# A change to a kernel

A Trainium2 kernel in Tile for eight cores. Each change is traced through the code before it is run; then its result is given, and at the end why.

## The inputs

From the reference program:

~~~python
kernel_name = 'mk_seq_postln_d1_jaxref_r2_810fc7'
_drawn_inputs = setup_float32
def setup_float32(seed: int=0):
    np.random.seed(seed)
    _w = jnp.asarray
    def _L0_attn_setup():
        import jax, jax.numpy as jnp
        import numpy as np
        NUM_HEADS = 16
        key = jax.random.key(0)
        kx, kq, kk, kv = jax.random.split(key, 4)
        N, S, D = (2, 2048, 512)
        scale = 1.0 / np.sqrt(D)
        x = jax.random.normal(kx, (N, S, D), dtype=jnp.float32)
        Wq = jax.random.normal(kq, (D, D), dtype=jnp.float32) * scale
        Wk = jax.random.normal(kk, (D, D), dtype=jnp.float32) * scale
        Wv = jax.random.normal(kv, (D, D), dtype=jnp.float32) * scale
        return {'x': x, 'Wq': Wq, 'Wk': Wk, 'Wv': Wv}
    _L0_attn_in = _L0_attn_setup()
    def _L0_ffn_setup():
        import jax, jax.numpy as jnp
        import numpy as np
        MAX_VAL = 100.0
        key = jax.random.key(0)
        k1, k2, k3 = jax.random.split(key, 3)
        B, S, D_IN, D_OUT = (4, 4096, 512, 512)
        x = jax.random.normal(k1, (B, S, D_IN), dtype=jnp.float32)
        weights = jax.random.normal(k2, (D_OUT, D_IN), dtype=jnp.float32)
        scale = jnp.ones((D_OUT,), dtype=jnp.float32)
        bias = jax.random.normal(k3, (D_OUT,), dtype=jnp.float32)
        return {'x': x, 'weights': weights, 'scale': scale, 'bias': bias}
    _L0_ffn_in = _L0_ffn_setup()
    _d = {'L0_attn_x': _L0_attn_in['x'], 'L0_attn_Wq': _L0_attn_in['Wq'], 'L0_attn_Wk': _L0_attn_in['Wk'], 'L0_attn_Wv': _L0_attn_in['Wv'], 'L0_ffn_weights': _L0_ffn_in['weights'], 'L0_ffn_scale': _L0_ffn_in['scale'], 'L0_ffn_bias': _L0_ffn_in['bias']}
    _x0 = _d['L0_attn_x']
    _d['L0_attn_x'] = jax.random.normal(jax.random.fold_in(jax.random.key(0), 1), (4, 2048, 512), dtype=_x0.dtype)
    del _x0
    return _d
def setup_float32(seed=0):
    import zlib
    import numpy as np
    out = dict(_drawn_inputs(seed))
    spreads = {'L0_ffn_scale': (1.0, 0.2)}
    factors = {}
    for name, (base, spread) in spreads.items():
        noise = np.random.default_rng([zlib.crc32(name.encode()), seed]).standard_normal(out[name].shape)
        drawn = base * np.exp(spread * noise) if base else spread * noise
        out[name] = jnp.asarray(drawn.astype(out[name].dtype))
    for name, factor in factors.items():
        out[name] = (out[name] * factor).astype(out[name].dtype)
    return out
def setup_inputs():
    return {k: jnp.asarray(v).astype(jnp.bfloat16) for k, v in setup_float32(0).items()}
~~~

## The kernel

This version passes the check below.

~~~python
from concourse import mybir, bass
from concourse.libnrt import PhysicalAddress, get_dma_mask_from_physical, logical_to_physical_core_id
N_CORES = 8
BLOCKS = [(0, 0, 512), (0, 512, 256), (0, 768, 256), (1, 0, 256), (1, 256, 256), (1, 512, 256),
          (2, 0, 256), (2, 256, 256), (3, 0, 256), (3, 256, 256), (2, 512, 256), (3, 512, 256),
          (1, 768, 256), (2, 768, 128), (3, 768, 128), (2, 896, 128), (3, 896, 128)]
RING = 24
SW = 15
DIRECT = 12
def input_shard_spec():
    return {}
def kernel(tc, ins, outs):
    nc = tc.nc
    bf = mybir.dt.bfloat16
    f32 = mybir.dt.float32
    ACT = mybir.ActivationFunctionType
    ALU = mybir.AluOpType
    ET = mybir.EngineType
    PSUM = bass.MemoryType.PSUM
    x = ins["L0_attn_x"]
    Wq, Wk, Wv = ins["L0_attn_Wq"], ins["L0_attn_Wk"], ins["L0_attn_Wv"]
    Wf, fs, fb = ins["L0_ffn_weights"], ins["L0_ffn_scale"], ins["L0_ffn_bias"]
    out = outs[0]
    out_rows = out[:, :, :].rearrange("n s d -> (n s) d").rearrange("(r t p) d -> t p r d", r=8, p=128)
    of = out[:, :, :].rearrange("n s d -> (n s) d")
    scale = 1.0 / (32.0 ** 0.5)
    xf = x[:, :, :].rearrange("n s d -> (n s) d")
    pid = nc.sync.partition_id()
    own = nc.sync.snap(pid * 1024)
    oth = nc.sync.snap((pid // 2) * 2048 + ((pid + 1) % 2) * 1024)
    import contextlib
    with contextlib.ExitStack() as es:
        ces = es.enter_context(contextlib.ExitStack())
        const = es.enter_context(tc.tile_pool(name="const", bufs=1))
        work = es.enter_context(tc.tile_pool(name="work", bufs=3))
        psA = es.enter_context(tc.tile_pool(name="psA", bufs=1, space=PSUM))
        p1s = contextlib.ExitStack()
        psB = {"w": 2}
        psO = es.enter_context(tc.tile_pool(name="psO", bufs=1, space=PSUM))
        psB["p"] = p1s.enter_context(tc.tile_pool(name="psB1", bufs=1, space=PSUM))
        Wqk = const.tile([128, 8, 512], bf, name="Wqk")
        WqT, WkT = Wqk[:, 0:4, :], Wqk[:, 4:8, :]
        WvT = const.tile([128, 4, 512], bf, name="WvT")
        WfT = const.tile([128, 4, 512], bf, name="WfT")
        xTs = [const.tile([128, 8, 512], bf, name=f"xT{j}") for j in range(2)]
        xT = [xTs[j // 2][:, 4 * (j % 2):4 * (j % 2) + 4, :] for j in range(4)]
        KT = const.tile([128, 4, 2048], bf, name="KT")
        QT = const.tile([128, 4, 1024], bf, name="QT")
        V = const.tile([128, 16, 512], bf, name="V")
        ring = const.tile([128, RING, 512], bf, name="ring")
        xr = const.tile([128, 8, 512], bf, name="xr")
        w0 = [ring[:, 16 + i, :] for i in range(3)]
        scb = const.tile([128, 512], bf, name="scb")
        brow = const.tile([128, 512], bf, name="brow")
        orow = const.tile([128, 128], bf, name="orow")
        ident = const.tile([128, 128], bf, name="ident")
        sel = const.tile([128, 4], bf, name="sel")
        ones = const.tile([128, 32], bf, name="ones")
        rall = const.tile([128, 128], f32, name="rall")
        mhalf = const.tile([128, 4], f32, name="mhalf")
        epst = const.tile([128, 1], f32, name="epst")
        nc.scalar.preload_act_table_set("natural_log_exp_and_others")
        nc.sync.dma_start(out=w0[0], in_=Wk[0:128, :])
        nc.sync.dma_start(out=w0[1], in_=Wq[0:128, :])
        nc.sync.dma_start(out=xr[:, 0:4, :], in_=xf[bass.ds(own, 512), :].rearrange("(t p) d -> p t d", p=128))
        nc.sync.dma_start(out=w0[2], in_=Wv[0:128, :])
        def load_wT(dst, src, r0, r1):
            for c in range(4):
                nc.sync.dma_start_transpose(dst[:, c, r0:r1], src[r0:r1, c * 128:(c + 1) * 128])
        def load_xT(ck):
            base = own if ck < 2 else oth
            for c in range(4):
                nc.sync.dma_start_transpose(xT[ck][:, c, :],
                                            xf[bass.ds(base + (ck % 2) * 512, 512), c * 128:(c + 1) * 128])
        load_xT(1)
        load_xT(2)
        load_xT(3)
        load_wT(WqT, Wq, 128, 512)
        load_wT(WkT, Wk, 128, 512)
        load_wT(WvT, Wv, 128, 512)
        load_wT(WfT, Wf, 0, 512)
        nc.sync.dma_start(out=xr[:, 4:8, :], in_=xf[bass.ds(own + 512, 512), :].rearrange("(t p) d -> p t d", p=128))
        warm = const.tile([128, 256], bf, name="warm")
        nc.vector.memset(warm[:], 0.0)
        nc.gpsimd.memset(ident[:], 0.0)
        nc.gpsimd.affine_select(out=ident[:], in_=ident[:], compare_op=ALU.not_equal, fill=1.0,
                                base=0, pattern=[[-1, 128]], channel_multiplier=1)
        nc.vector.memset(ones[:], 1.0)
        nc.vector.memset(mhalf[:], -0.5)
        nc.vector.memset(epst[:], 1e-5)
        nc.gpsimd.memset(sel[:], 0.0)
        nc.gpsimd.affine_select(out=sel[:], in_=sel[:], compare_op=ALU.not_equal, fill=1.0,
                                base=0, pattern=[[-32, 4]], channel_multiplier=1)
        nc.vector.memset(brow[:], 0.0)
        nc.vector.memset(orow[:], 0.0)
        nc.vector.memset(orow[0:1, :], 1.0)
        nc.gpsimd.dma_start(out=brow[0:1, :], in_=fb[:].rearrange("(a d) -> a d", a=1))
        nc.gpsimd.dma_start(out=scb[:], in_=fs[:].rearrange("(a d) -> a d", a=1).to_broadcast([128, 512]))
        late = []
        def later(fn):
            late.append(fn)
        def run_late():
            while late:
                late.pop(0)()
        late2 = []
        def later2(fn):
            late2.append(fn)
        def run_late2():
            run_late()
            while late2:
                late2.pop(0)()
        def misc(shape=(128, 512)):
            run_late()
            return psO.tile(list(shape), f32, name="misc", tag="misc")
        def proj_K(g, ck, ps=None):
            p = ps if ps is not None else misc()
            for c in range(4):
                nc.tensor.matmul(p[:, :], lhsT=WkT[:, c, g * 128:(g + 1) * 128], rhs=xT[ck][:, c, :],
                                 start=(c == 0), stop=(c == 3))
            later(lambda: nc.vector.tensor_copy(KT[:, g, ck * 512:(ck + 1) * 512], p[:, :]))
        def proj_Q(g, j, act=False, ps=None):
            p = ps if ps is not None else misc()
            for c in range(4):
                nc.tensor.matmul(p[:, :], lhsT=WqT[:, c, g * 128:(g + 1) * 128], rhs=xT[j][:, c, :],
                                 start=(c == 0), stop=(c == 3))
            if act:
                nc.scalar.copy(QT[:, g, j * 512:(j + 1) * 512], p[:, :])
            else:
                later(lambda: nc.vector.tensor_copy(QT[:, g, j * 512:(j + 1) * 512], p[:, :]))
        def proj_V(g, ck, ps=None):
            p = (misc() if ps is None else ps)[:, :].rearrange("p (a b) -> p a b", a=4)
            for i in range(4):
                for c in range(4):
                    nc.tensor.matmul(p[:, i, :], lhsT=xT[ck][:, c, i * 128:(i + 1) * 128],
                                     rhs=WvT[:, c, g * 128:(g + 1) * 128],
                                     start=(c == 0), stop=(c == 3), skip_group_check=True)
            later(lambda: nc.vector.tensor_copy(V[:, ck * 4:(ck + 1) * 4, g * 128:(g + 1) * 128], p))
        def prep_ffn(c):
            t = work.tile([128, 512], bf, name="wsgn", tag="wsgn")
            nc.vector.tensor_scalar(t[:], WfT[:, c, :], scalar1=0.0, scalar2=2.0, op0=ALU.is_ge, op1=ALU.mult)
            nc.vector.scalar_tensor_tensor(WfT[:, c, :], t[:], -1.0, scb[:], op0=ALU.add, op1=ALU.mult)
        units = []
        ustart = []
        for bi, (g, q0, qn) in enumerate(BLOCKS):
            m = 512 // qn
            ustart.append(len(units))
            for kg in range(16 // m):
                for h in range(4):
                    units.append((bi, g, kg, h, q0, qn, m))
        ustart.append(len(units))
        n_units = len(units)
        chunks = []
        s = 0
        while s < n_units:
            for sz in (3, 2 if len(chunks) < 2 * SW else 3):
                e = min(s + sz, n_units)
                chunks.append((s, e))
                s = e
        uit = {}
        for ci, (a, b) in enumerate(chunks):
            for u in range(a, b):
                uit[u] = ci // 2
        S_tiles = {}
        pvt = {}
        def emit_S(ci):
            s, e = chunks[ci]
            if s == e:
                return
            t = bank(ci % 2)
            S_tiles[ci] = t
            mm = max(units[u][6] for u in range(s, e))
            for k in range(mm):
                for u in range(s, e):
                    bi, g, kg, h, q0, qn, m = units[u]
                    if k >= m:
                        continue
                    kt = kg * m + k
                    nc.tensor.matmul(t[:, u - s, k * qn:(k + 1) * qn],
                                     lhsT=KT[32 * h:32 * h + 32, g, kt * 128:(kt + 1) * 128],
                                     rhs=QT[32 * h:32 * h + 32, g, q0:q0 + qn],
                                     start=True, stop=True, skip_group_check=True)
        def emit_exp(ci):
            s, e = chunks[ci]
            t = S_tiles.pop(ci, None)
            a = s
            while a < e:
                b = min(e, (a // RING + 1) * RING)
                nc.scalar.activation(ring[:, a % RING:a % RING + (b - a), :], t[:, a - s:b - s, :], ACT.Exp, scale=scale)
                a = b
        def emit_PV(s, e):
            for u in range(s, e):
                bi, g, kg, h, q0, qn, m = units[u]
                if kg == 0 and h == 0:
                    acc = psO.tile([128, 512], f32, name="acc", tag="acc")
                    if qn == 512:
                        pvt[bi] = (acc[:, :], psB["p"].tile([128, 512], f32, name="sm", tag="sm")[:, :])
                    else:
                        pvt[bi] = (acc[:, 0:256], acc[:, 256:512])
            mm = max(units[u][6] for u in range(s, e))
            for k in range(mm):
                for u in range(s, e):
                    bi, g, kg, h, q0, qn, m = units[u]
                    if k >= m:
                        continue
                    kt = kg * m + k
                    pv = pvt[bi][0]
                    nc.tensor.matmul(pv[32 * h:32 * h + 32, 0:qn],
                                     lhsT=V[:, kt, g * 128 + h * 32:g * 128 + h * 32 + 32],
                                     rhs=ring[:, u % RING, k * qn:(k + 1) * qn],
                                     start=(kt == 0), stop=(kt == 15), skip_group_check=True)
        def emit_add(o):
            bi, g, kg, h, q0, qn, m = units[o * 8]
            r0 = (o * 8) % RING
            if bi >= DIRECT:
                return None
            pa = work.tile([128, 2048], bf, name="pa", tag="pa", bufs=2)
            if m == 1:
                nc.vector.tensor_tensor(pa[:].rearrange("p (a b) -> p a b", a=4), ring[:, r0:r0 + 4, :],
                                        ring[:, r0 + 4:r0 + 8, :], op=ALU.add)
            else:
                nc.vector.tensor_tensor(pa[:].rearrange("p (a b) -> p a b", a=8), ring[:, r0:r0 + 8, 0:256],
                                        ring[:, r0:r0 + 8, 256:512], op=ALU.add)
            return pa
        def emit_sum(o, pa):
            bi, g, kg, h, q0, qn, m = units[o * 8]
            sm = pvt[bi][1]
            n_o = (16 // m) * 4 // 8
            oo = o - ustart[bi] // 8
            if pa is None:
                todo = []
                for a in range(2):
                    for k in range(m):
                        todo.append([ring[:, (o * 8 + a * 4 + hh) % RING, k * qn:(k + 1) * qn] for hh in range(4)])
            elif m == 1:
                todo = [[pa[:, hh * 512:(hh + 1) * 512] for hh in range(4)]]
            else:
                parts = 256 // qn
                todo = []
                for a in range(2):
                    for k in range(parts):
                        todo.append([pa[:, (a * 4 + hh) * 256 + k * qn:(a * 4 + hh) * 256 + (k + 1) * qn] for hh in range(4)])
            for i, row in enumerate(todo):
                for hh in range(4):
                    nc.tensor.matmul(sm[32 * hh:32 * hh + 32, 0:qn], lhsT=ones[:], rhs=row[hh],
                                     start=(qn == 512 and oo == 0 and i == 0),
                                     stop=(oo == n_o - 1 and i == len(todo) - 1),
                                     skip_group_check=True)
        def group_evac(bi, g, q0, qn, act=False):
            pv, sm = pvt.pop(bi)
            aT = work.tile([128, 512], bf, name="aT", tag="aT", bufs=2)
            sT = work.tile([128, 512], bf, name="sT", tag="sT", bufs=2)
            nc.vector.tensor_scalar(sT[:, 0:qn], sm[:, 0:qn], scalar1=1e38, scalar2=None, op0=ALU.min)
            if act:
                nc.scalar.copy(aT[:, 0:qn], pv[:, 0:qn])
            else:
                nc.vector.tensor_copy(aT[:, 0:qn], pv[:, 0:qn])
            return aT, sT
        def rows_sum(bi, qn, sT, p):
            nt = qn // 128
            for t in range(nt):
                nc.tensor.matmul(p[:, t * 4:t * 4 + 4], lhsT=sT[:, t * 128:(t + 1) * 128], rhs=sel[:], start=True, stop=True,
                                 skip_group_check=True)
            rc0 = sum(b[2] // 32 for b in BLOCKS[:bi])
            rc = rall[:, rc0:rc0 + nt * 4].rearrange("p (t h) -> p t h", t=nt)
            later(lambda: nc.vector.reciprocal(rc, p[:, 0:nt * 4].rearrange("p (t h) -> p t h", t=nt)))
            return rc
        def rows_val(bi, g, q0, qn, aT, rc, p):
            nt = qn // 128
            for t in range(nt):
                nc.tensor.matmul(p[:, t * 128:(t + 1) * 128], lhsT=aT[:, t * 128:(t + 1) * 128], rhs=ident[:], start=True,
                                 stop=True, skip_group_check=True)
            t0 = q0 // 128
            def fin():
                an = work.tile([128, 4, 128], f32, name="an", tag="an", bufs=2)
                nc.vector.tensor_tensor(an[:, 0:nt, :].rearrange("p t (h e) -> p t h e", h=4),
                                        p[:, 0:nt * 128].rearrange("p (t h e) -> p t h e", t=nt, h=4),
                                        rc.unsqueeze(3).to_broadcast([128, nt, 4, 32]), op=ALU.mult)
                eng = nc.vector if bi > DIRECT else nc.gpsimd
                eng.tensor_tensor(out=xr[:, t0:t0 + nt, g * 128:(g + 1) * 128], in0=an[:, 0:nt, :],
                                  in1=xr[:, t0:t0 + nt, g * 128:(g + 1) * 128], op=ALU.add)
            later(fin)
        def ln_stats(src, tag, act=False):
            nt = len(src)
            mv = work.tile([128, 4, 2], f32, name="mv" + tag, tag="mv" + tag)
            for t in range(nt):
                st = work.tile([128, 6], f32, name="st", tag="st")
                nc.vector.bn_stats(st[:], src[t])
                nc.vector.bn_aggr(mv[:, t, :], st[:])
            rs = work.tile([128, 4], f32, name="rs" + tag, tag="rs" + tag)
            if act:
                lv = work.tile([128, 4], f32, name="lv" + tag, tag="lv" + tag)
                nc.scalar.activation(lv[:, 0:nt], mv[:, 0:nt, 1], ACT.Ln, bias=epst[:, 0:1])
                nc.scalar.activation(rs[:, 0:nt], lv[:, 0:nt], ACT.Exp, scale=-0.5)
                return mv, rs
            nc.gpsimd.tensor_scalar(rs[:, 0:nt], mv[:, 0:nt, 1], scalar1=1e-5, scalar2=None, op0=ALU.add)
            nc.gpsimd.tensor_tensor(out=rs[:, 0:nt], in0=rs[:, 0:nt], in1=mhalf[:, 0:nt], op=ALU.pow)
            return mv, rs
        def ln_apply(dst, src, mv, rs, t, eng):
            eng.tensor_scalar(dst, src, scalar1=mv[:, t, 0:1], scalar2=rs[:, t:t + 1],
                                    op0=ALU.subtract, op1=ALU.mult)
        evs = [xTs[0], xTs[1], Wqk] + [const.tile([128, 8, 514 if t == 4 else 512], bf, name=f"ev{t}") for t in range(5)]
        for e in evs[3:]:
            nc.gpsimd.memset(e[:], 0.0)
        evs = [evs[3], evs[4], evs[5], evs[6], evs[0], evs[1], evs[2], evs[7]]
        hb = {}
        hT = {}
        h2 = {}
        l1 = {}
        l2 = {}
        def ln1_stats(t, act=False):
            l1[t] = ln_stats([xr[:, t, :]], "a", act)
        def ln1_apply(t, eng):
            hb[t] = work.tile([128, 512], bf, name="hb", tag="hb", bufs=4)
            ln_apply(hb[t][:], xr[:, t, :], *l1.pop(t), 0, eng)
        def h_tr(t, alloc=misc, act=False):
            p = alloc((128, 4, 128))
            for c in range(4):
                nc.tensor.matmul(p[:, c, :], lhsT=hb[t][:, c * 128:(c + 1) * 128], rhs=ident[:], start=True, stop=True,
                                 skip_group_check=True)
            hT[t] = work.tile([128, 4, 128], bf, name="hT", tag="hT", bufs=2)
            if act:
                nc.scalar.copy(hT[t][:], p[:, :, :])
            else:
                later(lambda: nc.vector.tensor_copy(hT[t][:], p[:, :, :]))
        def ffn(t, alloc=misc, eng=None):
            p = alloc((128, 512))
            nc.tensor.matmul(p[:, :], lhsT=orow[:], rhs=brow[:], start=True, stop=False)
            for c in range(4):
                nc.tensor.matmul(p[:, :], lhsT=hT[t][:, c, :], rhs=WfT[:, c, :], start=False, stop=(c == 3))
            def fin():
                y = work.tile([128, 512], f32, name="y", tag="y", bufs=2)
                nc.vector.tensor_scalar(y[:], p[:, :], scalar1=100.0, scalar2=-100.0, op0=ALU.min, op1=ALU.max)
                h2[t] = work.tile([128, 512], f32, name="h2", tag="h2", bufs=3)
                (eng or nc.gpsimd).tensor_tensor(out=h2[t][:], in0=y[:], in1=hb[t][:], op=ALU.add)
            later(fin)
        def ln2_stats(t, act=False):
            l2[t] = ln_stats([h2[t][:]], "b", act)
        ccs = {}
        guard = {}
        def open_cc():
            cm = tc.collective(replica_groups=[list(range(8))], shared_outs=[e[:] for e in evs], sems=8)
            ccs["cc"] = ces.enter_context(cm)
        def check_range():
            fo = work.tile([128, 514], bf, name="fo7", tag="fo7", bufs=1)
            mx = work.tile([128, 2], f32, name="mx", tag="mx", bufs=1)
            nc.vector.tensor_reduce(mx[:, 0:1], rall[:], axis=mybir.AxisListType.X, op=ALU.max)
            nc.vector.tensor_reduce(mx[:, 1:2], rall[:], axis=mybir.AxisListType.X, op=ALU.min)
            nc.vector.tensor_scalar(mx[:, 1:2], mx[:, 1:2], scalar1=1e-30, scalar2=None, op0=ALU.is_lt)
            nc.vector.scalar_tensor_tensor(fo[:, 512:513], mx[:, 0:1], 1e20, mx[:, 1:2], op0=ALU.is_gt, op1=ALU.max)
            nc.vector.tensor_copy(fo[:, 513:514], fo[:, 512:513])
            guard["fo"] = fo
        def send(t, eng):
            cc = ccs["cc"]
            last = t == 7
            fo = guard["fo"] if last else work.tile([128, 512], bf, name="fo", tag="fo", bufs=3)
            ln_apply(fo[:, 0:512], h2[t][:], *l2.pop(t), 0, eng)
            for arm in tc.SwitchCoreId([ET.Pool]):
                rank = arm.logical % 8
                home = arm.logical - rank
                phys = [logical_to_physical_core_id(home + r, arm.node_id_4, trn_type="TRN2") for r in range(8)]
                masks = [get_dma_mask_from_physical(p, phys[0]) for p in phys]
                pa = PhysicalAddress.from_phys(phys[0], node_id=arm.node_id_4)
                cc.remote_dma(evs[t][:, rank, :], fo[:], remote_sem=cc.sems[t], pid=pa.pnc, routing_id=pa.rid,
                              dma_engine_mask=masks[rank])
                if rank == 0:
                    cc.wait_inc(cc.sems[t], sum(bin(m).count("1") for m in masks), acquire=[evs[t][:]])
            nc.sync.dma_start(out=out_rows[t], in_=evs[t][:, :, 0:512])
        fill = []
        chains = []
        STAGES = [
            (0, 1, lambda t: later2(lambda: ln1_stats(t))),
            (0, 2, lambda t: later2(lambda: ln1_apply(t, nc.vector))),
            (2, 1, lambda t: h_tr(t)),
            (1, 2, lambda t: ffn(t)),
            (0, 1, lambda t: later2(lambda: ln2_stats(t))),
            (0, 1, lambda t: later2(lambda: send(t, nc.vector))),
        ]
        def at(it, fn, kind=1):
            fill.append((it, len(fill), fn, kind))
        def run_fill(it, slot):
            fill.sort(key=lambda z: (z[0], z[1]))
            free = [1]
            def ok(kind):
                if kind == 0:
                    return slot == 1
                if free[0] and (slot == 1 or kind == 2):
                    free[0] = 0
                    return True
                return False
            todo, keep = [], []
            for f in fill:
                (todo if f[0] <= it and ok(f[3]) else keep).append(f)
            fill[:] = keep
            for f in todo:
                f[2]()
            for ch in list(chains):
                due, t, k = ch
                kind, gap, fn = STAGES[k]
                if due > it or not ok(kind):
                    continue
                fn(t)
                ch[0], ch[2] = it + (1 if t == 6 else gap), k + 1
                if ch[2] == len(STAGES):
                    chains.remove(ch)
        def bank(i):
            if i == 0:
                return psA.tile([128, 3, 512], f32, name="SA", tag="SA")
            return psB["p"].tile([128, psB["w"], 512], f32, name="SB", tag="SB")
        with tc.manual_schedule(engines={ET.PE, ET.Activation, ET.DVE}):
            def po(tag):
                return psO.tile([128, 512], f32, name=tag, tag=tag)
            def sm1():
                return psB["p"].tile([128, 512], f32, name="sm", tag="sm")
            wm = po("misc")
            for i in range(14):
                nc.tensor.matmul(wm[:, 0:256], lhsT=warm[:, 0:128], rhs=warm[:, 0:256], start=True, stop=True,
                                 skip_group_check=True)
            def tr4(ps, srcs):
                for i, sr in enumerate(srcs):
                    nc.tensor.matmul(ps[:, i * 128:(i + 1) * 128], lhsT=sr, rhs=ident[:],
                                     start=True, stop=True, skip_group_check=True)
            def as4(ps):
                return ps.rearrange("p (c d) -> p c d", c=4)
            p = po("acc")
            tr4(p, [w0[0][:, c * 128:(c + 1) * 128] for c in range(4)])
            nc.vector.tensor_copy(WkT[:, :, 0:128], as4(p[:]))
            p = sm1()
            tr4(p, [w0[1][:, c * 128:(c + 1) * 128] for c in range(4)])
            nc.scalar.copy(WqT[:, :, 0:128], as4(p[:]))
            spots = [bank(0)[:, 0, :], bank(1)[:, 0, :], po("misc"), po("acc")]
            for c in range(4):
                tr4(spots[c], [xr[:, t, c * 128:(c + 1) * 128] for t in range(4)])
                if c % 2 == 0:
                    nc.vector.tensor_copy(xT[0][:, c, :], spots[c][:, :])
                else:
                    nc.scalar.copy(xT[0][:, c, :], spots[c][:, :])
            proj_K(0, 0, ps=sm1())
            run_late()
            proj_Q(0, 0, act=True, ps=bank(1)[:, 0, :])
            def wv0():
                m0 = po("acc")
                tr4(m0, [w0[2][:, c * 128:(c + 1) * 128] for c in range(4)])
                nc.vector.tensor_copy(WvT[:, :, 0:128], as4(m0[:]))
            at(0, lambda: (wv0(), proj_K(0, 1)))
            for i, fn in enumerate([lambda: proj_V(0, 0, sm1()), lambda: proj_V(0, 1), lambda: proj_K(0, 2),
                                    lambda: proj_V(0, 2), lambda: proj_K(0, 3), lambda: proj_V(0, 3),
                                    lambda: proj_Q(0, 1)]):
                at([1, 3, 4, 6, 7, 9, 11][i], fn)
            first = {1: 3, 2: 6, 3: 8}
            second = {1: 5, 2: 10, 3: 11}
            it_cc = uit[ustart[10]] + 2
            order = []
            for g in range(1, 4):
                u0 = ustart[first[g]]
                order.append((uit[u0] - 3, lambda g=g: proj_Q(g, 0)))
                order.append((min(uit[ustart[second[g]]] - 3, it_cc - 4), lambda g=g: proj_Q(g, 1)))
                for ck in range(4):
                    order.append((uit[u0 + 8 * ck] - 2.5, lambda g=g, ck=ck: proj_K(g, ck)))
                    order.append((uit[u0 + 8 * ck] - 0.5, lambda g=g, ck=ck: proj_V(g, ck)))
            order.sort(key=lambda z: z[0])
            slot = 10.0 ** 9
            for dl, fn in reversed(order):
                slot = min(slot - 1.1, dl)
                at(int(slot), fn)
            for c in range(4):
                at(uit[ustart[8]] + 2 * c, lambda c=c: later2(lambda: prep_ffn(c)), 0)
            at(it_cc, open_cc, 0)
            def tail(st):
                g, q0, qn = BLOCKS[-1]
                cnt = [0]
                def alloc(shape):
                    cnt[0] += 1
                    tg = ["acc", "SA", "misc", "SB"][cnt[0] % 4]
                    if tg == "SA":
                        p = bank(0)[:, 0, :]
                    elif tg == "SB":
                        p = bank(1)[:, 0, :]
                    else:
                        p = po(tg)
                    if len(shape) == 3:
                        n = shape[1] * shape[2]
                        return p[:, 0:n].rearrange("p (a b) -> p a b", a=shape[1])
                    return p
                bi = len(BLOCKS) - 1
                rc = rows_sum(bi, qn, st["s"], alloc((128, 512)))
                run_late()
                rows_val(bi, g, q0, qn, st["a"], rc, alloc((128, 512)))
                run_late()
                steps = [lambda t: ln1_stats(t, True), lambda t: ln1_apply(t, nc.vector),
                         lambda t: h_tr(t, alloc, True), lambda t: ffn(t, alloc, nc.vector),
                         lambda t: ln2_stats(t, True), lambda t: send(t, nc.vector)]
                wd = alloc((128, 512))
                for i in range(7):
                    nc.tensor.matmul(wd[:, :], lhsT=WfT[:, 0, 0:128], rhs=WfT[:, 0, :], start=True, stop=True,
                                     skip_group_check=True)
                run_late2()
                act = [(q0 // 128, 0)] + [(ch[1], ch[2]) for ch in chains]
                while act:
                    nxt = []
                    for t, k in act:
                        steps[k](t)
                        if k == 3 and t == 7:
                            check_range()
                        run_late()
                        if k + 1 < len(steps):
                            nxt.append((t, k + 1))
                    act = nxt
            def block_end(gi, it):
                g, q0, qn = BLOCKS[gi]
                st = {}
                run_late()
                st["a"], st["s"] = group_evac(gi, g, q0, qn, act=gi == len(BLOCKS) - 1)
                def r1():
                    st["r"] = rows_sum(gi, qn, st["s"], misc())
                def r2():
                    rows_val(gi, g, q0, qn, st["a"], st["r"], misc())
                def r12():
                    p = misc()
                    rc = rows_sum(gi, qn, st["s"], p[:, 256:512])
                    rows_val(gi, g, q0, qn, st["a"], rc, p[:, 0:256])
                if gi == len(BLOCKS) - 1:
                    tail(st)
                    return
                if gi == 0:
                    p1s.close()
                    psB["p"] = es.enter_context(tc.tile_pool(name="psB2", bufs=1, space=PSUM))
                    psB["w"] = 3
                    assert it == SW - 1
                    at(it + 1, r1, 2)
                    at(it + 2, r2, 2)
                else:
                    at(it + 1, r12, 2)
                if g == 3:
                    t0, nt = q0 // 128, qn // 128
                    for t in range(nt):
                        chains.append([it + (2 if nt == 1 else 3) + 3 * t, t0 + t, 0])
            n_it = (len(chunks) + 1) // 2
            next_pv = 0
            gi = 0
            pas = []
            it = 0
            while True:
                if 2 * it < len(chunks):
                    emit_S(2 * it)
                    emit_exp(2 * it)
                if it > 0:
                    run_fill(it, 1)
                if 2 * it + 1 < len(chunks):
                    emit_S(2 * it + 1)
                    emit_exp(2 * it + 1)
                if it == 0:
                    run_fill(it, 1)
                if it > 1:
                    for o in pas:
                        emit_sum(*o)
                    pas = []
                while it > 1 and gi < len(BLOCKS):
                    small = gi + 1 >= DIRECT
                    if next_pv == ustart[gi + 1]:
                        block_end(gi, it)
                        gi += 1
                        if not small:
                            break
                        continue
                    avail = chunks[min(2 * it - 1, len(chunks) - 1)][1]
                    e = min(avail // 4 * 4, ustart[gi + 1])
                    if e <= next_pv:
                        break
                    emit_PV(next_pv, e)
                    for o in range(next_pv // 8, e // 8):
                        pa = emit_add(o)
                        if pa is None:
                            emit_sum(o, None)
                        else:
                            pas.append((o, pa))
                    next_pv = e
                    if gi < DIRECT:
                        break
                if gi == len(BLOCKS):
                    break
                run_fill(it, 2)
                run_late2()
                it += 1
        ces.close()
        i32 = mybir.dt.int32
        fl = work.tile([128, 1], bf, name="fl", tag="fl", bufs=1)
        nc.vector.tensor_reduce(fl[:], evs[7][:, :, 512:513].rearrange("p r f -> p (r f)"),
                                axis=mybir.AxisListType.X, op=ALU.max)
        pf = psO.tile([128, 512], f32, name="misc", tag="misc")
        nc.tensor.matmul(pf[0:1, 0:1], lhsT=fl[:], rhs=ones[:, 0:1], start=True, stop=True)
        fi = work.tile([1, 1], i32, name="fi", tag="fi", bufs=1)
        nc.vector.tensor_scalar(fi[:], pf[0:1, 0:1], scalar1=1.0, scalar2=None, op0=ALU.min)
        flag = nc.values_load(fi[0:1, 0:1], min_val=0, max_val=1)
        with tc.If(flag > 0):
            def ps(tag):
                if tag in ("SA", "SB"):
                    return bank(0 if tag == "SA" else 1)
                return psO.tile([128, 512], f32, name=tag, tag=tag)
            def tr4(p, srcs):
                for i, sr in enumerate(srcs):
                    nc.tensor.matmul(p[:, i * 128:(i + 1) * 128], lhsT=sr, rhs=ident[:], start=True, stop=True,
                                     skip_group_check=True)
            nat = evs[1][:, 4:8, :]
            fT = [evs[0][:, 0:4, :], evs[0][:, 4:8, :], evs[1][:, 0:4, :]]
            for W, dst in zip((Wq, Wk, Wv), fT):
                nc.sync.dma_start(out=nat, in_=W[:, :].rearrange("(t p) d -> p t d", p=128))
                for c in range(4):
                    p = ps("misc")
                    tr4(p, [nat[:, t, c * 128:(c + 1) * 128] for t in range(4)])
                    nc.vector.tensor_copy(dst[:, c, :], p[:])
            with tc.For_i(0, 4, 1) as b:
                for hf in range(2):
                    nc.sync.dma_start(out=evs[2 + hf][:], in_=xf[bass.ds(b * 2048 + hf * 1024, 1024), :].rearrange("(t p) d -> p t d", p=128))
                for ck in range(4):
                    for c in range(4):
                        p = ps("misc")
                        tr4(p, [evs[2 + ck // 2][:, 4 * (ck % 2) + t, c * 128:(c + 1) * 128] for t in range(4)])
                        nc.vector.tensor_copy(xT[ck][:, c, :], p[:])
                for ck in range(4):
                    for g in range(4):
                        p = ps("misc")
                        for c in range(4):
                            nc.tensor.matmul(p[:], lhsT=fT[1][:, c, g * 128:(g + 1) * 128], rhs=xT[ck][:, c, :],
                                             start=(c == 0), stop=(c == 3))
                        nc.vector.tensor_copy(KT[:, g, ck * 512:(ck + 1) * 512], p[:])
                        p = ps("misc")
                        for c in range(4):
                            nc.tensor.matmul(p[:], lhsT=xT[ck][:, c, g * 128:(g + 1) * 128], rhs=fT[2][:, c, :],
                                             start=(c == 0), stop=(c == 3))
                        nc.vector.tensor_copy(V[:, 4 * ck + g, :], p[:])
                for hf in range(2):
                    for j in range(2):
                        for g in range(4):
                            p = ps("misc")
                            for c in range(4):
                                nc.tensor.matmul(p[:], lhsT=fT[0][:, c, g * 128:(g + 1) * 128],
                                                 rhs=xT[2 * hf + j][:, c, :], start=(c == 0), stop=(c == 3))
                            nc.vector.tensor_copy(QT[:, g, j * 512:(j + 1) * 512], p[:])
                    with tc.For_i(0, 8, 1) as i:
                        qc = work.tile([128, 4, 128], bf, name="aT", tag="aT", bufs=2)
                        nc.vector.tensor_copy(qc[:], QT[:, :, bass.ds(i * 128, 128)])
                        rows = work.tile([128, 512], f32, name="y", tag="y", bufs=2)
                        for h in range(16):
                            g, r = h // 4, 32 * (h % 4)
                            sa, sb = ps("SA"), ps("SB")
                            for ck in range(4):
                                nc.tensor.matmul((sa[:, ck, :] if ck < 3 else sb[:, 0, :]),
                                                 lhsT=qc[r:r + 32, g, :], rhs=KT[r:r + 32, g, ck * 512:(ck + 1) * 512],
                                                 start=True, stop=True, skip_group_check=True)
                            m3 = work.tile([128, 4], f32, name="m3", tag="rsa")
                            nc.vector.tensor_reduce(m3[:, 0:1], sa[:].rearrange("p a b -> p (a b)"),
                                                    axis=mybir.AxisListType.X, op=ALU.max)
                            nc.vector.tensor_reduce(m3[:, 1:2], sb[:, 0, :], axis=mybir.AxisListType.X, op=ALU.max)
                            nc.vector.tensor_tensor(out=m3[:, 2:3], in0=m3[:, 0:1], in1=m3[:, 1:2], op=ALU.max)
                            nc.vector.tensor_scalar(m3[:, 3:4], m3[:, 2:3], scalar1=-scale, scalar2=None, op0=ALU.mult)
                            pe = work.tile([128, 2048], bf, name="pa", tag="pa", bufs=2)
                            nc.scalar.activation(pe[:, 0:1536], sa[:].rearrange("p a b -> p (a b)"), ACT.Exp,
                                                 scale=scale, bias=m3[:, 3:4])
                            nc.scalar.activation(pe[:, 1536:2048], sb[:, 0, :], ACT.Exp, scale=scale, bias=m3[:, 3:4])
                            sm2 = work.tile([128, 2], f32, name="sm2", tag="lvb")
                            nc.vector.tensor_reduce(sm2[:, 0:1], pe[:], axis=mybir.AxisListType.X, op=ALU.add)
                            nc.vector.reciprocal(sm2[:, 1:2], sm2[:, 0:1])
                            o = ps("acc")
                            for k4 in range(4):
                                p = ps("misc")
                                tr4(p, [pe[:, (4 * k4 + k) * 128:(4 * k4 + k + 1) * 128] for k in range(4)])
                                pT = work.tile([128, 512], bf, name="sT", tag="sT", bufs=2)
                                nc.vector.tensor_copy(pT[:], p[:])
                                for k in range(4):
                                    nc.tensor.matmul(o[:, 0:32], lhsT=pT[:, k * 128:(k + 1) * 128],
                                                     rhs=V[:, 4 * k4 + k, h * 32:(h + 1) * 32],
                                                     start=(k4 == 0 and k == 0), stop=(k4 == 3 and k == 3))
                            nc.vector.tensor_scalar(rows[:, h * 32:(h + 1) * 32], o[:, 0:32], scalar1=sm2[:, 1:2],
                                                    scalar2=None, op0=ALU.mult)
                        hp = work.tile([128, 512], f32, name="h2", tag="h2", bufs=3)
                        nc.vector.tensor_tensor(out=hp[:], in0=rows[:],
                                                in1=evs[2 + hf][:, bass.ds(i, 1), :].rearrange("p a d -> p (a d)"), op=ALU.add)
                        hbf = work.tile([128, 512], bf, name="hb", tag="hb", bufs=4)
                        ln_apply(hbf[:], hp[:], *ln_stats([hp[:]], "a", True), 0, nc.vector)
                        p = ps("misc")
                        tr4(p, [hbf[:, c * 128:(c + 1) * 128] for c in range(4)])
                        hTf = work.tile([128, 512], bf, name="hT", tag="hT", bufs=2)
                        nc.vector.tensor_copy(hTf[:], p[:])
                        p = ps("misc")
                        nc.tensor.matmul(p[:], lhsT=orow[:], rhs=brow[:], start=True, stop=False)
                        for c in range(4):
                            nc.tensor.matmul(p[:], lhsT=hTf[:, c * 128:(c + 1) * 128], rhs=WfT[:, c, :], start=False,
                                             stop=(c == 3))
                        yy = work.tile([128, 512], f32, name="y", tag="y", bufs=2)
                        nc.vector.tensor_scalar(yy[:], p[:], scalar1=100.0, scalar2=-100.0, op0=ALU.min, op1=ALU.max)
                        hq = work.tile([128, 512], f32, name="h2", tag="h2", bufs=3)
                        nc.vector.tensor_tensor(out=hq[:], in0=yy[:], in1=hbf[:], op=ALU.add)
                        ff = work.tile([128, 512], bf, name="fo", tag="fo", bufs=3)
                        ln_apply(ff[:], hq[:], *ln_stats([hq[:]], "b", True), 0, nc.vector)
                        nc.sync.dma_start(out=of[bass.ds(b * 2048 + hf * 1024 + i * 128, 128), :], in_=ff[:])
~~~

## The check

Each version is built for the chip and then run in the instruction-level simulator with its race detector on. The run must end, and the outputs must be finite and agree with the reference within bounds. A version can fail by a data race, a semaphore race, a deadlock, NaN or inf, wrong values, a read of memory that it has not written, or a refusal by the build. The simulator fills memory that was never written with NaN and refuses most reads of bytes that still belong to an earlier tile. Tile gives a tile its slot at its first write; tiles of one tag take their slots in the order in which the code first writes them, while other ready work may be reordered; a deadlock over slots is found when the kernel is built.

## Change 1, to the kernel above

~~~diff
--- before.py
+++ after.py
@@ -3,10 +3,9 @@
 N_CORES = 8
 BLOCKS = [(0, 0, 512), (0, 512, 256), (0, 768, 256), (1, 0, 256), (1, 256, 256), (1, 512, 256),
           (2, 0, 256), (2, 256, 256), (3, 0, 256), (3, 256, 256), (2, 512, 256), (3, 512, 256),
-          (1, 768, 256), (2, 768, 128), (3, 768, 128), (2, 896, 128), (3, 896, 128)]
-RING = 24
+          (1, 768, 128), (2, 768, 128), (3, 768, 128), (1, 896, 128), (2, 896, 128), (3, 896, 128)]
+RING = 32
 SW = 15
-DIRECT = 12
 def input_shard_spec():
     return {}
 def kernel(tc, ins, outs):
@@ -211,8 +210,6 @@
         def emit_add(o):
             bi, g, kg, h, q0, qn, m = units[o * 8]
             r0 = (o * 8) % RING
-            if bi >= DIRECT:
-                return None
             pa = work.tile([128, 2048], bf, name="pa", tag="pa", bufs=2)
             if m == 1:
                 nc.vector.tensor_tensor(pa[:].rearrange("p (a b) -> p a b", a=4), ring[:, r0:r0 + 4, :],
@@ -275,7 +272,7 @@
                 nc.vector.tensor_tensor(an[:, 0:nt, :].rearrange("p t (h e) -> p t h e", h=4),
                                         p[:, 0:nt * 128].rearrange("p (t h e) -> p t h e", t=nt, h=4),
                                         rc.unsqueeze(3).to_broadcast([128, nt, 4, 32]), op=ALU.mult)
-                eng = nc.vector if bi > DIRECT else nc.gpsimd
+                eng = nc.vector if bi == len(BLOCKS) - 1 else nc.gpsimd
                 eng.tensor_tensor(out=xr[:, t0:t0 + nt, g * 128:(g + 1) * 128], in0=an[:, 0:nt, :],
                                   in1=xr[:, t0:t0 + nt, g * 128:(g + 1) * 128], op=ALU.add)
             later(fin)
@@ -377,31 +374,39 @@
         ]
         def at(it, fn, kind=1):
             fill.append((it, len(fill), fn, kind))
-        def run_fill(it, slot):
+        def run_fill(it, heavy, small):
             fill.sort(key=lambda z: (z[0], z[1]))
             free = [1]
+            w = [0]
             def ok(kind):
                 if kind == 0:
-                    return slot == 1
-                if free[0] and (slot == 1 or kind == 2):
+                    return True
+                if free[0] and ((kind == 1 and heavy) or (kind == 2 and small)):
                     free[0] = 0
+                    w[0] += (0, 4, 1)[kind]
                     return True
                 return False
-            todo, keep = [], []
+            todo, keep, go = [], [], []
             for f in fill:
                 (todo if f[0] <= it and ok(f[3]) else keep).append(f)
             fill[:] = keep
             for f in todo:
-                f[2]()
+                go.append(f[2])
             for ch in list(chains):
                 due, t, k = ch
                 kind, gap, fn = STAGES[k]
                 if due > it or not ok(kind):
                     continue
-                fn(t)
-                ch[0], ch[2] = it + (1 if t == 6 else gap), k + 1
+                go.append(lambda fn=fn, t=t: fn(t))
+                ch[0], ch[2] = it + gap, k + 1
                 if ch[2] == len(STAGES):
                     chains.remove(ch)
+            return w[0], go
+        def keep_warm(n):
+            wd = misc()
+            for i in range(n):
+                nc.tensor.matmul(wd[:, :], lhsT=ident[:], rhs=KT[:, 0, 0:512], start=True, stop=True,
+                                 skip_group_check=True)
         def bank(i):
             if i == 0:
                 return psA.tile([128, 3, 512], f32, name="SA", tag="SA")
@@ -460,7 +465,7 @@
             order.sort(key=lambda z: z[0])
             slot = 10.0 ** 9
             for dl, fn in reversed(order):
-                slot = min(slot - 1.1, dl)
+                slot = min(slot - 1.6, dl)
                 at(int(slot), fn)
             for c in range(4):
                 at(uit[ustart[8]] + 2 * c, lambda c=c: later2(lambda: prep_ffn(c)), 0)
@@ -482,6 +487,11 @@
                         return p[:, 0:n].rearrange("p (a b) -> p a b", a=shape[1])
                     return p
                 bi = len(BLOCKS) - 1
+                run_late2()
+                for f in sorted(fill, key=lambda z: (z[0], z[1])):
+                    f[2]()
+                    run_late()
+                fill.clear()
                 rc = rows_sum(bi, qn, st["s"], alloc((128, 512)))
                 run_late()
                 rows_val(bi, g, q0, qn, st["a"], rc, alloc((128, 512)))
@@ -493,7 +503,6 @@
                 for i in range(7):
                     nc.tensor.matmul(wd[:, :], lhsT=WfT[:, 0, 0:128], rhs=WfT[:, 0, :], start=True, stop=True,
                                      skip_group_check=True)
-                run_late2()
                 act = [(q0 // 128, 0)] + [(ch[1], ch[2]) for ch in chains]
                 while act:
                     nxt = []
@@ -507,9 +516,10 @@
                     act = nxt
             def block_end(gi, it):
                 g, q0, qn = BLOCKS[gi]
+                last = gi == len(BLOCKS) - 1
                 st = {}
                 run_late()
-                st["a"], st["s"] = group_evac(gi, g, q0, qn, act=gi == len(BLOCKS) - 1)
+                st["a"], st["s"] = group_evac(gi, g, q0, qn, act=last)
                 def r1():
                     st["r"] = rows_sum(gi, qn, st["s"], misc())
                 def r2():
@@ -518,7 +528,7 @@
                     p = misc()
                     rc = rows_sum(gi, qn, st["s"], p[:, 256:512])
                     rows_val(gi, g, q0, qn, st["a"], rc, p[:, 0:256])
-                if gi == len(BLOCKS) - 1:
+                if last:
                     tail(st)
                     return
                 if gi == 0:
@@ -533,52 +543,74 @@
                 if g == 3:
                     t0, nt = q0 // 128, qn // 128
                     for t in range(nt):
-                        chains.append([it + (2 if nt == 1 else 3) + 3 * t, t0 + t, 0])
-            n_it = (len(chunks) + 1) // 2
+                        chains.append([it + 3 + 3 * t, t0 + t, 0])
             next_pv = 0
             gi = 0
             pas = []
             it = 0
-            while True:
+            while gi < len(BLOCKS):
+                early = it < SW
+                w, go = run_fill(it, True, False) if early else (0, [])
                 if 2 * it < len(chunks):
                     emit_S(2 * it)
                     emit_exp(2 * it)
                 if it > 0:
-                    run_fill(it, 1)
+                    for fn in go:
+                        fn()
                 if 2 * it + 1 < len(chunks):
                     emit_S(2 * it + 1)
                     emit_exp(2 * it + 1)
                 if it == 0:
-                    run_fill(it, 1)
+                    for fn in go:
+                        fn()
+                adds = []
+                pw = 0
+                burst = False
                 if it > 1:
-                    for o in pas:
-                        emit_sum(*o)
-                    pas = []
-                while it > 1 and gi < len(BLOCKS):
-                    small = gi + 1 >= DIRECT
-                    if next_pv == ustart[gi + 1]:
+                    lastb = gi == len(BLOCKS) - 1
+                    end = ustart[gi + 1]
+                    avail = chunks[min(2 * it - 1, len(chunks) - 1)][1]
+                    e = min(avail // 4 * 4, end)
+                    if next_pv == end:
+                        for o in pas:
+                            emit_sum(*o)
+                            pw += 1
+                        pas = []
                         block_end(gi, it)
                         gi += 1
-                        if not small:
-                            break
-                        continue
-                    avail = chunks[min(2 * it - 1, len(chunks) - 1)][1]
-                    e = min(avail // 4 * 4, ustart[gi + 1])
-                    if e <= next_pv:
-                        break
-                    emit_PV(next_pv, e)
-                    for o in range(next_pv // 8, e // 8):
-                        pa = emit_add(o)
-                        if pa is None:
-                            emit_sum(o, None)
-                        else:
-                            pas.append((o, pa))
-                    next_pv = e
-                    if gi < DIRECT:
-                        break
+                    elif e > next_pv and (early or lastb or e == end or avail - next_pv >= 16):
+                        for o in pas:
+                            emit_sum(*o)
+                            pw += 1
+                        pas = []
+                        e = min(e, next_pv + 16)
+                        pw += (e - next_pv) // 4
+                        burst = e - next_pv > 8
+                        emit_PV(next_pv, e)
+                        adds = list(range(next_pv // 8, e // 8))
+                        next_pv = e
+                        if lastb and e == end:
+                            for o in adds:
+                                emit_sum(o, None)
+                            adds = []
+                            block_end(gi, it)
+                            gi += 1
                 if gi == len(BLOCKS):
                     break
-                run_fill(it, 2)
+                if adds:
+                    o = adds.pop(0)
+                    pas.append((o, emit_add(o)))
+                if early:
+                    w, go = run_fill(it, False, w == 0)
+                else:
+                    w, go = run_fill(it, not burst, True)
+                    if pw + w < 4:
+                        keep_warm(4 - pw - w)
+                for fn in go:
+                    fn()
+                run_late()
+                for o in adds:
+                    pas.append((o, emit_add(o)))
                 run_late2()
                 it += 1
         ces.close()
~~~

### Trace

1. Hunks in order.
 - BLOCKS: (1,768,256) splits into (1,768,128) and (1,896,128), giving 18 entries. RING goes 24 to 32 and DIRECT goes away.
 - `emit_add`: never returns None, so 128-wide blocks go through tag `pa`.
 - `fin`: Pool does the residual add for all but the last block.
 - `run_fill`: takes `heavy, small`, returns `w, go`; chain gap loses its t == 6 case.
 - `keep_warm`: new matmuls into tag `misc`.
 - Slot spacing goes 1.1 to 1.6.
 - `tail`: drains late work and `fill` first.
 - `block_end`: uses `last`; chains start at it+3.
 - Main loop: PV in bursts up to 16 units, sums deferred, adds split around `go`.

2. Names and shapes. The printed uses of DIRECT and `n_it` are all removed. Units per block are 64, then 11 of 32, then 6 of 16: 512 in all. Starts are 0, 64, 96 ... 416, 432 ... 496, all multiples of 8, so `units[o * 8]` never straddles a block. `rall` columns: 4096/32 = 128, still full. `first`/`second` name blocks 3, 5, 6, 8, 10, 11, whose entries did not move.

3. Space. Ring grows by 8 KiB. Const: 16384 (weights) + 16384 (xT) + 16384 (KT) + 8192 (QT) + 16384 (V) + 32768 (ring) + 8192 (xr) + about 3744 small + 40992 (ev) = 159424. Work: `pa` 8192, `h2` 6144, `an`, `y`, `hb` 4096 each, `wsgn`, `fo` 3072 each, `aT`, `sT`, `hT` 2048 each, the rest about 1800: near 40.7 KB. The total is about 200,160 bytes against the 208 KiB (212,992) the Trainium skill's SBUF page calls usable. It fits by about 12.5 KiB.

4. Can an exp overwrite a ring slot before its PV is issued? Exp end is E(it) = 5(it+1) to it 14 (75), then 75 + 6(it-14). From it 15 up to the last block, PV needs `avail - next_pv >= 16` or `e == end`, with avail = E(it-1).
 - it 13 reaches 64; it 14 calls `block_end(0, 14)`, satisfying `assert it == SW - 1`.
 - it 15: 75-64 = 11, skipped. it 16: 81-64 = 17, PV 64..80; E(16) = 87 was issued first, limit 96.
 - it 19: PV 80..96. it 20: block end. it 21: 111-96 = 15, skipped. it 22: PV 96..112, after E = 123 against limit 128.
 - Middle: it 37 has 207-192 = 15, skipped; it 38 issues E = 219 against 224. it 54: 315 against 320. it 70: 411 against 416.
 - End: it 77 skips at 15, E = 453 against 464; it 85 has E = 501 against 512; it 86 takes 480..496.
 The margin falls to 5 units but never below zero. Both adds of a burst are issued in the same iteration, before the next exp. Closed.

5. Are projections issued before their readers, with one fill per iteration and heavy work barred in bursts? Due times after 1.6 spacing: group 1 Q 10, K0 11, V0 13, K1 15, K2 16, V1 18, K3 19, V2 21, V3 23, Q1 24; group 2 from 26 to 39; group 3 from 40 to 53; Q(2,1) 57, Q(3,1) 59. Walking the loop with bursts and the small items:
 - Group 1: K0 at 12 (S at 23), K1 15 (25), K2 17 (26), K3 21 (27); V0 13, V1 20 (PV at 27), V2 23, V3 25 (PV at 30). Q(1,1) at 26, S at 34.
 - Group 2: Q 28, K0 29 (39), K1 33 (41), K2 34 (42), K3 37 (43); V0 31, V1 36 (PV 43), V2 39, V3 41 (PV 46).
 - Group 3: Q 42, K0 44, K1 45, K2 50 (S at 53), K3 52 (54); V0 47, V1 49 (PV 54), V2 53, V3 55 (PV at 56).
 - Q(2,1) at 57 for S at 61; Q(3,1) slips past burst 59 to 60 for S at 66.
 Late work runs after PV, so V(3,3) at 55 for PV at 56 is tightest; `run_late()` issues its copy in 55. All arrive before use.

6. Does anything touch `evs` memory after `open_cc`? It opens at it 63; the last reader of xT and Wqk in the main loop is Q(3,1) at 60. `keep_warm` reads `ident` and `KT`, neither in `evs`, both written long before.

7. Could deferred row work deadlock `aT`/`sT` (bufs=2)? r1 runs at 16, r2 at 18, before `block_end(1, 20)`. Then r12 runs at 22, 27, 32 (blocks 1, 2, 3), later 58, 64, 69, 74, 77, 80, 82, 85, each before the second-next evacuation. Block 16's r12, due at 88, is met by the last block's evacuation at 88: two live tiles for two slots. `tail` drains it from `fill` before `rows_sum` of block 17.

8. `pa` has 2 slots and a burst makes two. The next burst issues `for o in pas: emit_sum` before its adds; `block_end` does the same. No add queues ahead of the sum freeing its slot.

9. PSUM bits. Sums for qn < 512 never set start. The block's first PV per quadrant (kt 0) clears that bank and quadrant, columns 256.. included, as the Trainium skill's PSUM page states for the zero region. Sums always follow their own block's first PV; evacuation precedes the next block's `acc`. For m = 4, PV order has kt 0 first and kt 15 last. `pa` then has `parts` = 2, n_o = 2, covering all four q-slices. The last block sums straight from the ring with `None`: 2 x 4 rows of four heads in each of two `emit_sum` calls, all 16 units, no later exp.

10. psB: the pool swap at it 14 follows that iteration's 2-wide SB; it 15 uses 3. `keep_warm` opens `misc` only after `run_late` has issued the earlier reader; nobody reads its result, and its successors follow on the same PE stream.

11. LN inputs. t 0 stats at 60 follow block 8's r12 at 58; t 4 at 76 follows 74; t 6 at 84 follows 77, 80, 82. t 7 follows the drained r12 and block 17's own. At 88 the only chain left is t 6 at stage 3 (`h_tr` at 87), so `tail` starts with (7,0) and (6,3). `check_range` still runs after all 128 `rall` columns. Pool's extra residual adds take SBUF operands only, legal there.

12. Weighing: no fault met. The riskiest accesses are the exp at it 38, 54 and 70, five units short of an unread slot, closed by `avail - next_pv >= 16` with RING 32, and V(3,3), one iteration ahead of its reader. The forecast is that the version passes; the residue of risk is a miscount in this schedule.

Verdict before the run: it passes the check (chance of passing: 88 in 100).

### Result

The version passed the check.

## Why change 1 passed

A near version read memory that it had not written, or went out of bounds:

~~~text
concourse.bass_interp.WorkerFailure: Worker process crashed during simulation: 1 (exit code 1), 2 (exit code 1), 3 (exit code 1), 4 (exit code 1), 5 (exit code 1), 6 (exit code 1), 7 (exit code 1), 8 (exit code 1)
Worker 1 raised RuntimeError: Attempt to read data for sbuf tensor rall_127 (id: 22) accessed memory that's partially uninitialized
(The other workers' errors are in this exception's `raised`, and on stderr.)
~~~

From that version to this one:

~~~diff
--- before.py
+++ after.py
@@ -489,4 +489,8 @@
                 bi = len(BLOCKS) - 1
                 run_late2()
+                for f in sorted(fill, key=lambda z: (z[0], z[1])):
+                    f[2]()
+                    run_late()
+                fill.clear()
                 rc = rows_sum(bi, qn, st["s"], alloc((128, 512)))
                 run_late()
~~~

It could most easily have broken where the second-last block's row work meets the end. In `block_end` that work, `r12`, is only queued: `at(it + 1, r12, 2)`. It writes that block's columns of `rall` through `nc.vector.reciprocal(rc, ...)`. By the trace's count the second-last block ends at it 87, so `r12` is due at 88, and at 88 the loop evacuates the last block and enters `tail`, then breaks before `run_fill`. Nothing in the loop would run it.

In this version `tail` runs what is left: `for f in sorted(fill, ...)`, `f[2]()`, `run_late()`, `fill.clear()`. So that block's columns of `rall` are written, and the residual add into `xr` for that block is issued, before `rows_sum` of the last block and before `check_range`.

The near version lacks exactly those lines. Its message says a read of `rall_127` met memory "partially uninitialized". The message names the tensor but not the instruction. Every other read of `rall` takes one block's own columns, after that block's reciprocal, so only `check_range`, which reads `rall[:]` whole, meets the four columns that the skipped block never wrote. The rule that decides is the check's: a read of unwritten memory is refused. Elsewhere, ring reuse is held by `avail - next_pv >= 16` with `RING = 32`.

The trace in hindsight. The forecast was right. Step 7 decided it: the last `r12`, "due at 88", is drained by `tail`; step 11 ties the drain to `check_range` and `rall`. That the last `r12` is still queued when the loop ends is confirmed by the near run, which fails without the drain. Step 5's "V(3,3) at 55 for PV at 56 is tightest" holds for the groups it walks. Block 8 starts at unit 288; V(3,3) serves its units from 312, and the bursts take 288..304 at 54 and 304..320 at 56, while K(3,3), "52 (54)", has one iteration more. False: step 5's "K1 15 (25), K2 17 (26)" and step 7's "r1 runs at 16, r2 at 18". `at` numbers an entry with `len(fill)`, which has shrunk to 32 by it 14, so r1 sorts ahead of K(1,1), though both are due at 15. So r1 runs at 15 and r2 at 16, a burst that bars heavy work; K(1,1) runs at 17 and K(1,2) at 18, still well before their S at 25 and 26, and the rest of the walk is unchanged. Step 12 ranked ring slots and V(3,3) as riskiest and left the drain out; its list of iterations five units short is also incomplete, since 22, 30, 46, 62, 78 and 86 have the same margin. The result settles the ring margin and the schedule in the simulator; a chip was not run.

To carry over. When a scheduler change moves deferred work to a later iteration, check that whatever is still queued when the loop breaks is run before the tail reads the buffers it fills.
